# A change to a kernel

A Trainium2 kernel in raw Bass. Each change is traced through the code before it is run; then its result is given, and at the end why.

## The inputs

From the reference program:

~~~python
kernel_name = 'mk_recurrent_d1_jaxref_r8_343409'
_drawn_inputs = setup_inputs
def setup_inputs(seed: int=0):
    np.random.seed(seed)
    _w = jnp.asarray
    def _L0_attn_setup():
        import jax, jax.numpy as jnp
        import numpy as np
        D_MODEL, N_HEADS, N_KV, HEAD_DIM, D_LAT = (128, 8, 2, 128, 32)
        N_REP = N_HEADS // N_KV
        B, T = (2, 256)
        key = jax.random.key(seed)
        ks = jax.random.split(key, 8)
        s = lambda fan_in: 1.0 / np.sqrt(fan_in)
        return {'x': jax.random.normal(ks[0], (B, T, D_MODEL), jnp.float32), 'wq': jax.random.normal(ks[1], (D_MODEL, N_HEADS * HEAD_DIM), jnp.float32) * s(D_MODEL), 'wk_down': jax.random.normal(ks[2], (D_MODEL, N_KV * D_LAT), jnp.float32) * s(D_MODEL), 'wv_down': jax.random.normal(ks[3], (D_MODEL, N_KV * D_LAT), jnp.float32) * s(D_MODEL), 'wk_up': jax.random.normal(ks[4], (D_LAT, HEAD_DIM), jnp.float32) * s(D_LAT), 'wv_up': jax.random.normal(ks[5], (D_LAT, HEAD_DIM), jnp.float32) * s(D_LAT), 'wo': jax.random.normal(ks[6], (N_HEADS * HEAD_DIM, D_MODEL), jnp.float32) * s(N_HEADS * HEAD_DIM)}
    _L0_attn_in = _L0_attn_setup()
    def _L0_ffn_setup():
        import jax, jax.numpy as jnp
        import numpy as np
        B, S, H = (8, 512, 128)
        NAV = 128
        E = 8
        F = 2 * H
        key = jax.random.key(seed)
        ks = jax.random.split(key, 12)
        def w(k, shape, fan_in):
            return jax.random.normal(k, shape, dtype=jnp.float32) / np.sqrt(fan_in)
        return {'hidden_states': jax.random.normal(ks[0], (B, S, H), dtype=jnp.float32), 'Wp1': w(ks[1], (H, NAV), H), 'bp1': jnp.zeros((NAV,), jnp.float32), 'Wp2': w(ks[2], (NAV, E), NAV), 'bp2': jnp.zeros((E,), jnp.float32), 'W1': w(ks[3], (E, H, F), H), 'b1': jnp.zeros((E, F), jnp.float32), 'W2': w(ks[4], (E, F, H), F), 'b2': jnp.zeros((E, H), jnp.float32), 'Wo': w(ks[5], (H, H), H), 'bo': jnp.zeros((H,), jnp.float32)}
    _L0_ffn_in = _L0_ffn_setup()
    _d = {'L0_attn_x': _L0_attn_in['x'], 'L0_attn_wq': _L0_attn_in['wq'], 'L0_attn_wk_down': _L0_attn_in['wk_down'], 'L0_attn_wv_down': _L0_attn_in['wv_down'], 'L0_attn_wk_up': _L0_attn_in['wk_up'], 'L0_attn_wv_up': _L0_attn_in['wv_up'], 'L0_attn_wo': _L0_attn_in['wo'], 'L0_ffn_Wp1': _L0_ffn_in['Wp1'], 'L0_ffn_bp1': _L0_ffn_in['bp1'], 'L0_ffn_Wp2': _L0_ffn_in['Wp2'], 'L0_ffn_bp2': _L0_ffn_in['bp2'], 'L0_ffn_W1': _L0_ffn_in['W1'], 'L0_ffn_b1': _L0_ffn_in['b1'], 'L0_ffn_W2': _L0_ffn_in['W2'], 'L0_ffn_b2': _L0_ffn_in['b2'], 'L0_ffn_Wo': _L0_ffn_in['Wo'], 'L0_ffn_bo': _L0_ffn_in['bo']}
    _x0 = _d['L0_attn_x']
    _d['L0_attn_x'] = jax.random.normal(jax.random.fold_in(jax.random.key(seed), 1), (32, 256, 128), dtype=_x0.dtype)
    del _x0
    return _d
def setup_inputs(seed=0):
    import zlib
    import numpy as np
    out = dict(_drawn_inputs(seed))
    spreads = {'L0_ffn_bp1': (0.0, 0.778),
     'L0_ffn_bp2': (0.0, 0.504),
     'L0_ffn_b1': (0.0, 2.0),
     'L0_ffn_b2': (0.0, 0.8),
     'L0_ffn_bo': (0.0, 0.8)}
    factors = {}
    for name, (base, spread) in spreads.items():
        noise = np.random.default_rng([zlib.crc32(name.encode()), seed]).standard_normal(out[name].shape)
        drawn = base * np.exp(spread * noise) if base else spread * noise
        out[name] = jnp.asarray(drawn.astype(out[name].dtype))
    for name, factor in factors.items():
        out[name] = (out[name] * factor).astype(out[name].dtype)
    return out
~~~

## The kernel

This version passes the check below. Parts that the changes do not touch are left out, as marked.

~~~python
import concourse.bass as bass
from concourse import mybir
from contextlib import ExitStack
import numpy as np
def layernorm_mla_attention_times_routed_ffn_gate(
    nc, x, wq, wk_down, wv_down, wk_up, wv_up, wo,
    Wp1, bp1, Wp2, bp2, W1, b1, W2, b2, Wo, bo, out,
):
    f32, f32r, bf16, f16 = mybir.dt.float32, mybir.dt.float32r, mybir.dt.bfloat16, mybir.dt.float16
    i32, u32 = mybir.dt.int32, mybir.dt.uint32
    ALU, ACT, AX = mybir.AluOpType, mybir.ActivationFunctionType, mybir.AxisListType
    B, T, D = x.shape
    L = wk_up.shape[0]
    G = wk_down.shape[1] // L
    HD = wk_up.shape[1]
    H = wq.shape[1] // HD
    R = H // G
    E, _, F = W1.shape
    FB, TB = F // 128, T // 128
    VW = L + 1
    VP = 2 * L + 2
# ... lines 22 to 24 left out
    W1_AT, W2O_AT, B2O_AT, B1_AT = 0, F, 2 * F, 2 * F + D
    EW = B1_AT + FB
# ... lines 27 to 30 left out
    CYC = 4
    ctx = ExitStack()
    with ctx:
        def sb(name, shape, dt=f32):
            return ctx.enter_context(nc.sbuf_tensor(name, shape, dt))
        def sem(name):
            return ctx.enter_context(nc.semaphore(name))
        xnT_all = sb("xnT_all", [128, B, T])
        gate_all = sb("gate_all", [128, B, TB, D])
        v_all = sb("v_all", [128, B, TB, G, VP], f16)
        A = sb("A", [128, H * L])
        wkd = sb("wkd", [128, G * L])
        wvd = sb("wvd", [128, G * L])
        U = sb("U", [128, G, D])
        ident = sb("ident", [128, 128])
# ... lines 46 to 54 left out
        wsel = big[:, o:o + CYC * EW].rearrange("p (c w) -> p c w", c=CYC)
        o += CYC * EW
        hT = big[:, o:o + 2 * FB * T].rearrange("p (c f t) -> p c f t", c=2, f=FB)
# ... lines 58 to 64 left out
        wqT = flat[:, 2048:3072].rearrange("p (h d) -> p h d", h=H)
# ... lines 66 to 90 left out
        wvd_in = flat2[:, 5680:5744].rearrange("p (g l) -> p g l", g=G)
        wvd_rep = flat2[:, 5744:6000].rearrange("p (g r l) -> p g r l", g=G, r=R)
# ... lines 93 to 96 left out
        x_in = sb("x_in", [128, CYC, TB, D])
        xn = sb("xn", [128, CYC, TB, D])
        xT = sb("xT", [128, 2, T])
        stats = sb("stats", [128, 2, TB, 6])
        mv = sb("mv", [128, CYC, TB, 2])
        var_eps = sb("var_eps", [128, 2, TB])
        rstd = sb("rstd", [128, CYC, TB])
        xb = sb("xb", [128, 2, TB, D])
        zth = sb("zth", [128, CYC, TB, D])
        z, th = zth[:, 0:2, :, :], zth[:, 2:4, :, :]
# ... lines 107 to 112 left out
        m_row = sb("m_row", [H, T], f32r)
        v_w = sb("v_w", [128, CYC, TB, G, VP], f16)
        rden = sb("rden", [128, 2, TB, H])
        yn = xn[:, :, :, :].rearrange("p (c e) j d -> p c (e j d)", c=2).rearrange("p c (j h l) -> p c j h l", j=TB, h=H)
        yT = xT
        sg = xb
        res = zth
        bank = [ctx.enter_context(nc.psum_tensor(f"bank{i}", [128, 512], f32)) for i in range(8)]
        ld_router, ld_small, ld_wq, ld_w2 = sem("ld_router"), sem("ld_small"), sem("ld_wq"), sem("ld_w2")
        ld_wo, ld_w1 = sem("ld_wo"), sem("ld_w1")
        pool_set, pool_const = sem("pool_set"), sem("pool_const")
        dve_const = sem("dve_const")
        last_step = sem("last_step")
        small_T, small_cp = sem("small_T"), sem("small_cp")
        last_T, last_cp = sem("last_T"), sem("last_cp")
        nav_ps, nav_cp = sem("nav_ps"), sem("nav_cp")
        lg_ps, sel_step = sem("lg_ps"), sem("sel_step")
        selT_ps, sel_ready = sem("selT_ps"), sem("sel_ready")
        wqT_ps, wqT_cp = sem("wqT_ps"), sem("wqT_cp")
        w2T_ps, w2T_cp = sem("w2T_ps"), sem("w2T_cp")
        A_ps, U_ps, w2o_ps, b2o_ps = sem("A_ps"), sem("U_ps"), sem("w2o_ps"), sem("b2o_ps")
        A_cp, U_cp, tab_cp = sem("A_cp"), sem("U_cp"), sem("tab_cp")
        rep_ok, wvT_ps, wv_step, wvd_ps, wvd_ok = sem("rep_ok"), sem("wvT_ps"), sem("wv_step"), sem("wvd_ps"), sem("wvd_ok")
        bn_st, bn_ag = sem("bn_st"), sem("bn_ag")
        x1_ld = [sem(f"x1_ld{c}") for c in range(CYC)]
        eps_add, rstd_ok, xn_ok = sem("eps_add"), sem("rstd_ok"), sem("xn_ok")
        xT_ps, xT_ok, xT_kept, xb_ok = sem("xT_ps"), sem("xT_ok"), sem("xT_kept"), sem("xb_ok")
        wsel_ld = [sem(f"wsel_ld{c}") for c in range(CYC)]
        v_ps, v_hi_ok, v_kept, h_ps, h_ok, f2_ps, z_ok = (sem(n) for n in (
            "v_ps", "v_hi_ok", "v_kept", "h_ps", "h_ok", "f2_ps", "z_ok"))
        th_ok, gate_ok = sem("th_ok"), sem("gate_ok")
# ... lines 144 to 151 left out
        vw_ld = [sem(f"vw_ld{c}") for c in range(2)]
        pv_ps, rden_ok, yn_ok = sem("pv_ps"), sem("rden_ok"), sem("yn_ok")
        yT_ps, yT_ok, s_out, sg_ok, res_ok = (sem(n) for n in ("yT_ps", "yT_ok", "s_out", "sg_ok", "res_ok"))
        x2_ld = [sem(f"x2_ld{c}") for c in range(2)]
        out_st = [sem(f"out_st{c}") for c in range(2)]
        block = ctx.enter_context(nc.Block())
        Q_STACK_DMAS = R * 16
# ... lines 159 to 173 stand in the diff
            return b // n + (CYC // n) * w
        def count(eng, n, looped):
            return eng.snap(eng.to_reg(n)) if looped else n
        def remainder_of(t):
            return (lo_dve, (0, 1, 3).index(t) + 1) if t in (0, 1, 3) else (lo_pool, (2, 4, 5).index(t) + 1)
        PAIRS = (0, 2, 1, 3)
        def k_buf(b):
            return (b + 1) % CYC
        def live(b, looped):
            return looped or 0 <= b < B
        @block.sync
        def _(sp):
            ld = sp.dma_start
            ld(xlast, x[:, T - 1, :]).then_inc(ld_router, 16)
            ld(Wp1_sb, Wp1).then_inc(ld_router, 16)
            ld(bp1_sb, bp1.rearrange("(n o) -> n o", o=1)).then_inc(ld_router, 16)
            ld(Wp2_sb, Wp2).then_inc(ld_router, 16)
            ld(bp2_sb, bp2.rearrange("(o n) -> o n", o=1)).then_inc(ld_router, 16)
            ld(wup[:, 0, :], wk_up).then_inc(ld_small, 16)
            ld(wup[:, 1, :], wv_up).then_inc(ld_small, 16)
            ld(b1_sb, b1).then_inc(ld_small, 16)
# ... lines 195 to 210 stand in the diff
                    c = b % CYC
                    sp.wait_ge(ld_router, 80)
                    if b >= CYC:
                        sp.wait_ge(xn_ok, b + o - CYC + 1)
                    load_x(b, o, x1_ld, c)
                b = s - 1
                if live(b, looped):
                    c = b % CYC
                    if b == 0:
                        for q in (tab_cp, 7), (ld_w1, 48), (sel_ready, 1):
                            sp.wait_ge(*q)
                    expert = sp.value_load(sel_row[0:1, bass.ds(b + o, 1)], min_val=0, max_val=E - 1)
                    sp.wait_ge(ld_router, 80)
                    if b >= CYC:
                        sp.wait_ge(f2_ps, b + o - CYC + 1)
                        sp.wait_ge(h_ok, b + o - CYC + 1)
                        sp.wait_ge(xb_ok, b + o - CYC + 1)
                    sp.dma_start(wsel[:, c, :], table[:, bass.ds(expert, 1), :].rearrange("p o w -> p (o w)")).then_inc(wsel_ld[c], 16)
            run(sp, step1, LAGS1, FIRST1, lead=2)
            def step2(s, o, w, looped):
# ... lines 231 to 239 left out
                if s % 2 == 0 and live(pair, looped):
                    c = pair % CYC
                    made = count(sp, pair + o + 2, looped)
# ... lines 243 to 246 left out
                    for r in range(R):
                        if r == 2:
                            stack_max(1)
                        done = q_stacked[c // 2][r // 2]
# ... lines 251 to 256 left out
                if s % 2 == 1:
                    seqs = [b for b in (s - 2, s - 1) if live(b, looped)]
                    if seqs:
                        c, n = k_buf(seqs[0]), len(seqs)
                        made = count(sp, seqs[-1] + o + 1, looped)
# ... lines 262 to 299 left out
        def _(pool):
# ... lines 301 to 310 left out
            nc.gpsimd.tensor_copy(identb[:, :], ident[:, :]).then_inc(pool_const, 1)
            pool.wait_ge(last_step, 2)
            nc.gpsimd.tensor_scalar(rs_last, mv_last[:, 1:2], EPS, None, ALU.add).then_inc(last_step, 1)
            pool.wait_ge(last_step, 3)
            nc.gpsimd.tensor_tensor(rs_last, rs_last, neg_half[0:B, 0:1], ALU.pow).then_inc(last_step, 1)
            pool.wait_ge(ld_w1, 48)
            for r in range(R):
                last = nc.gpsimd.tensor_copy(wvd_rep[:, :, r, :], wvd_in)
            last.then_inc(rep_ok, 1)
            def step1(s, o, w, looped):
                b = s
                if live(b, looped):
                    c = b % CYC
                    made = count(pool, b + o + 1, looped)
                    pool.wait_ge(pool_const, 2)
                    pool.wait_ge(bn_ag, made)
                    nc.gpsimd.tensor_scalar(var_eps[:, b % 2, :], mv[:, c, :, 1], EPS, None, ALU.add).then_inc(eps_add, 1)
                    pool.wait_ge(eps_add, b + o + 1)
                    if b >= CYC:
                        pool.wait_ge(xn_ok, b + o - CYC + 1)
                    nc.gpsimd.tensor_tensor(rstd[:, c, :], var_eps[:, b % 2, :], neg_half[:, :], ALU.pow).then_inc(rstd_ok, 1)
                b = s - 4
                if live(b, looped):
                    c = b % CYC
                    pool.wait_ge(xn_ok, b + o + 1)
                    pool.wait_ge(wsel_ld[c], 16 * (uses(b, w, CYC) + 1))
                    if b >= 2:
                        pool.wait_ge(z_ok, b + o - 1)
# ... lines 339 to 345 stand in the diff
                    pool.wait_ge(pool_const, 2)
                    pool.wait_ge(exp_ok, made)
                    if t % 3 < 2:
                        upper = probs[:, t, :].rearrange("p (h q) -> p h q", h=2)[:, :, 0:128]
                        heads = 2
                    else:
                        upper = probs[:, t, :].rearrange("p (h q) -> p h q", h=R)
                        heads = R
                    nc.gpsimd.affine_select(out=upper, in_=upper, compare_op=ALU.is_ge, fill=0.0, base=0,
                                            pattern=[[0, heads], [1, 128]], channel_multiplier=-1).then_inc(causal_ok, 1)
                def remainder(b, t):
                    pool.wait_ge(p_hi_ok, PU * (b + o) + t + 1)
                    if b >= 2:
                        pool.wait_ge(pv_ps, H * TB * (b + o - 1))
                    nc.gpsimd.tensor_tensor(p_lo[:, b % 2, t, :], probs[:, t, :], p_hi[:, b % 2, t, :], ALU.subtract).then_inc(lo_pool, 1)
                if live(s - 5, looped):
                    cut(s - 5, PU - 3)
                    cut(s - 5, PU - 2)
                    remainder(s - 5, 2)
                    cut(s - 5, PU - 1)
                b = s - 7
                if live(b, looped):
                    pool.wait_ge(sg_ok, b + o + 1)
                    pool.wait_ge(x2_ld[b % CYC // 2], 16 * (uses(b, w, CYC) + 1))
                    if b >= CYC:
                        pool.wait_ge(out_st[b % CYC // 2], 16 * uses(b, w, CYC))
                    nc.gpsimd.tensor_tensor(res[:, b % CYC, :, :], sg[:, b % 2, :, :], x_in[:, b % CYC, :, :], ALU.add).then_inc(res_ok, 1)
                if live(s - 5, looped):
                    remainder(s - 5, PU - 2)
                    remainder(s - 5, PU - 1)
# ... lines 376 to 386 stand in the diff
            act.wait_ge(A_ps, 1)
            nc.scalar.mul(A[:, :], bank[0][:, 0:H * L], SCALE).then_inc(A_cp, 1)
            for i in range(4):
                act.wait_ge(w2o_ps, i + 1)
                nc.scalar.mul(table[:, 2 * i:2 * i + 2, W2O_AT:W2O_AT + F],
                              bank[2 + i][:, :].rearrange("p (e n) -> p e n", e=2), 0.3).then_inc(tab_cp, 1)
            def step1(s, o, w, looped):
                b = s - 3
                if live(b, looped):
                    if b == 0:
                        for q in (tab_cp, 7), (A_cp, 1), (U_cp, 1), (wvd_ok, 1), (selT_ps, 1):
                            act.wait_ge(*q)
                    act.wait_ge(xT_ok, b + o + 1)
                    nc.scalar.copy(xnT_all[:, bass.ds(b + o, 1), :].rearrange("p o t -> p (o t)"), xT[:, b % 2, :]).then_inc(xT_kept, 1)
                    act.wait_ge(v_ps, b + o + 1)
                    nc.scalar.copy(v_all[:, bass.ds(b + o, 1), :, :, 0:L].rearrange("p o j g l -> p (o j) g l"),
                                   bank[(1, 7)[b % 2]][:, 0:TB * G * L].rearrange("p (j g l) -> p j g l", j=TB, g=G)).then_inc(v_hi_ok, 1)
                b = s - 5
                if live(b, looped):
                    act.wait_ge(z_ok, b + o + 1)
                    if b >= 2:
                        act.wait_ge(gate_ok, b + o - 1)
                    nc.scalar.activation(th[:, b % 2, :, :], z[:, b % 2, :, :], ACT.Tanh, scale=0.5).then_inc(th_ok, 1)
                b = s - 3
                if live(b, looped):
                    if b >= 2:
                        act.wait_ge(f2_ps, b + o - 1)
                    act.wait_ge(wsel_ld[b % CYC], 16 * (uses(b, w, CYC) + 1))
                    act.wait_ge(h_ps, b + o + 1)
                    for f in range(FB):
# ... lines 417 to 423 stand in the diff
                        act.wait_ge(gate_ok, B)
                    if b >= 1:
                        done, n = remainder_of(t)
                        act.wait_ge(done, 3 * (b + o - 1) + n)
# ... lines 428 to 474 left out
                if live(b, looped):
                    act.wait_ge(yT_ps, b + o + 1)
                    if b >= 1:
                        act.wait_ge(s_out, b + o)
# ... lines 479 to 487 stand in the diff
            nc.vector.memset(k_stack[KR:KM, :, :, :].bitcast(f32), 1.0).then_inc(dve_const, 1)
            dve.wait_ge(ld_router, 80)
            nc.vector.bn_stats(st_last, xlast).then_inc(last_step, 1)
            dve.wait_ge(last_step, 1)
            nc.vector.bn_aggr(mv_last, st_last).then_inc(last_step, 1)
            dve.wait_ge(last_step, 4)
            nc.vector.tensor_scalar(xnlast, xlast, mv_last[:, 0:1], rs_last, ALU.subtract, ALU.mult).then_inc(last_step, 1)
            dve.wait_ge(last_T, 1)
            nc.vector.tensor_copy(lastT, bank[6][:, 32:32 + B]).then_inc(last_cp, 1)
            dve.wait_ge(small_T, 1)
            nc.vector.tensor_copy(wupT, bank[7][:, 32:96].rearrange("p (k l) -> p k l", k=2))
# ... lines 499 to 507 stand in the diff
            nc.vector.max(top8, logits).then_inc(sel_step, 1)
            dve.wait_ge(sel_step, 2)
            nc.vector.max_index(sel_idx[:, :], top8, logits).then_inc(sel_step, 1)
            dve.wait_ge(sel_step, 3)
# ... lines 512 to 517 stand in the diff
            dve.wait_ge(wv_step, 1)
            nc.vector.tensor_scalar(col_max, col_max, 1e-30, None, ALU.max).then_inc(wv_step, 1)
            dve.wait_ge(wv_step, 2)
            nc.vector.reciprocal(col_rcp, col_max).then_inc(wv_step, 1)
            dve.wait_ge(wv_step, 3)
            for g in range(G):
                last = nc.vector.tensor_scalar(wvdT[:, g, :], wvT[0:L, g, :], col_rcp[0:L, g:g + 1], None, ALU.mult)
# ... lines 525 to 598 stand in the diff
                        dve.wait_ge(pv_ps, H * TB * (b + o - 1))
                    dve.wait_ge(p_hi_ok, PU * (b + o) + t + 1)
                    nc.vector.tensor_tensor(p_lo[:, b % 2, t, :], probs[:, t, :], p_hi[:, b % 2, t, :], ALU.subtract).then_inc(lo_dve, 1)
                def maxima(b, u):
                    blk, pair = u // 4, PAIRS[u % 4]
# ... lines 604 to 622 left out
                for u in range(SU):
# ... lines 624 to 638 left out
                    if u == 7 and live(b, looped):
                        c = k_buf(b)
                        dve.wait_ge(k_hi_ok, b + o + 1)
                        nc.vector.tensor_tensor(k_parts[:, 1, c, :], bank[0][0:G * L, 0:T], k_parts[:, 0, c, :].bitcast(f32),
                                                ALU.subtract).then_inc(k_lo_ok, 1)
                    b = s - 7
                    if u == 2 and live(b, looped):
                        dve.wait_ge(s_out, b + o + 1)
                        if b >= 2:
                            dve.wait_ge(res_ok, b + o - 1)
# ... lines 649 to 658 stand in the diff
            tr(bank[7][:, 64:96], wup[:, 1, :], ident[0:L, 0:L])
            tr(bank[7][:, 96:96 + E], b2_sb, ident[0:E, 0:E])
            for f in range(FB):
                last = tr(bank[7][:, 104 + E * f:104 + E * f + E], b1_sb[:, 128 * f:128 * f + 128], ident[0:E, 0:E])
            last.then_inc(small_T, 1)
            pe.wait_ge(last_step, 5)
            tr(bank[6][:, 32:32 + B], xnlast, ident[0:B, 0:B]).then_inc(last_T, 1)
# ... lines 666 to 677 left out
            for i in range(E * FB):
                last = tr(bank[2 + i // 4][:, 128 * (i % 4):128 * (i % 4) + 128], W2_sb[:, i // FB, i % FB, :], ident[:, :])
                if i % 4 == 3:
                    last.then_inc(w2T_ps, 1)
            pe.wait_ge(sel_step, 4)
            mm(bank[6][0:1, 96:96 + B], selF, ident[0:B, 0:B], start=True, stop=True).then_inc(selT_ps, 1)
            pe.wait_ge(wqT_cp, 2)
            pe.wait_ge(tab_cp, 1)
            pe.wait_ge(rep_ok, 1)
            for g in range(G):
                last = tr(bank[7][:, 128 * g:128 * g + 128], wvd_rep[:, g, :, :].rearrange("p r l -> p (r l)"), ident[:, :])
            last.then_inc(wvT_ps, 1)
            for h in range(H):
                last = mm(bank[0][:, L * h:L * h + L], wqT[:, h, :], wupT[:, 0, :], start=True, stop=True)
            last.then_inc(A_ps, 1)
            pe.wait_ge(ld_wo, 48)
            for h in range(H):
                r, g = h % R, h // R
                last = mm(bank[1][L * r:L * r + L, D * g:D * g + D], wupT[:, 1, :], wo_sb[:, h, :], start=True, stop=True)
            last.then_inc(U_ps, 1)
            for i in range(E * FB):
                if i % 4 == 0:
                    pe.wait_ge(w2T_cp, i // 4 + 1)
# ... lines 701 to 706 stand in the diff
            last.then_inc(wvd_ps, 1)
            pe.wait_ge(wvd_ok, 1)
            pe.wait_ge(sel_ready, 1)
            for e in range(E):
                at = bank[6 + e // 4][:, 128 * (e % 4):128 * (e % 4) + 128]
                mm(at, b2rep[:, e, :], Wo_sb, start=True, stop=False)
# ... lines 713 to 763 stand in the diff
                def keys(b):
                    made = count(pe, b + o + 1, looped)
                    pe.wait_ge(pool_const, 2)
                    pe.wait_ge(q_lo_ok, made)
                    mm(bank[0][0:G * L, 0:T], wkd[:, :], xnT(b), start=True, stop=True).then_inc(k_ps, 1)
                def queries(b):
                    if b >= 4:
# ... lines 771 to 776 stand in the diff
                def transposed(b):
                    pe.wait_ge(yn_ok, TB * (b + o + 1))
                    if b >= 1:
                        pe.wait_ge(sg_ok, b + o)
                    for g in range(G):
                        for j in range(TB):
# ... lines 783 to 785 left out
                def projected(b):
                    pe.wait_ge(yT_ok, b + o + 1)
                    for j in range(TB):
                        for g in range(G):
                            last = mm(bank[7][:, D * j:D * j + D], yT[:, g, 128 * j:128 * j + 128], U[:, g, :], start=(g == 0), stop=(g == G - 1))
                    last.then_inc(s_out, 1)
                def scores(b, u):
                    c, blk, pair = b % CYC, u // 4, PAIRS[u % 4]
                    kc = k_buf(b)
                    if u in (0, 2):
# ... lines 796 to 801 stand in the diff
                    for i in range(2):
                        h = 2 * pair + i
                        mm(at[:, T * i:T * i + T], q_stack[0:KR, h % R, c, h // R, 128 * blk:128 * blk + 128], k_stack[0:KR, h // R, kc, :],
                           start=(i == 0), stop=False)
                    mm(at[:, :].rearrange("p (h k) -> p h k", h=2)[:, :, 128 * blk:128 * blk + 128], identb[:, :], causal[:, :, :],
                       start=False, stop=True).then_inc(s_ps, 1)
                def maxima_by_head(b):
# ... lines 809 to 813 left out
                    for j in range(TB):
                        last = tr(bank[0][0:H, 128 * j:128 * j + 128], neg_max[:, b % 2, j, :], ident[:, :])
                    last.then_inc(mT_ps, 1)
                def shifted(b, t):
# ... lines 818 to 823 stand in the diff
                    if kb == 0:
# ... lines 825 to 827 left out
                    mm(bank[4 + t % 2][:, :], k_stack[0:KM, g, k_buf(b), 128 * kb:128 * kb + 128], q, start=True, stop=True).then_inc(st_ps, 1)
                def weighted(b, blk, h):
                    c, g, r = b % 2, h // R, h % R
                    if g == 0 and r == 0:
                        if blk == 0:
# ... lines 833 to 838 stand in the diff
                    at = bank[(1, 6)[blk]][:, VW * h:VW * h + VW]
                    pieces = [(3 * g + r // 2, T * (r % 2) + 128 * blk, 0)]
                    if blk == 1:
                        pieces.append((3 * g + 2, 128 * r, 1))
                    for n, (t, off, kb) in enumerate(pieces):
                        v_lead, v_rest = v_w[:, b % CYC, kb, g, 0:VW], v_w[:, b % CYC, kb, g, VW:VW + L]
# ... lines 845 to 849 left out
                for u in range(SU):
# ... lines 851 to 864 left out
                    if u in (4, 7) and live(s - 5, looped):
                        g = (4, 7).index(u)
                        for blk in range(TB):
                            for r in range(R):
# ... lines 869 to 875 stand in the diff
def kernel(**inputs):
# ... lines 877 to 888 left out
~~~

## The check

Each version is built for the chip and then run in the instruction-level simulator with its race detector on. The run must end, and the outputs must be finite and agree with the reference within bounds. A version can fail by a data race, a semaphore race, a deadlock, NaN or inf, wrong values, a read of memory that it has not written, or a refusal by the build. The simulator fills memory that was never written with NaN and refuses most reads of bytes that still belong to an earlier tile.

## Change 1, to the kernel above

~~~diff
--- before.py
+++ after.py
@@ -159,15 +159,20 @@
         K_STACK_DMAS = 2 * G * 16
         x_v = x.rearrange("b (j p) d -> b p j d", p=128)
         out_v = out.rearrange("b (j p) d -> b p j d", p=128)
-        def run(eng, step, lags, first, lead=0):
+        def run(eng, step, lags, first, lead=0, begun=0, left=0):
             turns = (B - lead - first) // CYC
-            for s in range(first):
+            for s in range(begun, first):
                 step(s, 0, 0, False)
             with eng.Fori(0, turns) as i:
                 for s in range(first, first + CYC):
                     step(s, i * CYC, i, True)
-            for s in range(first + turns * CYC, B + lags):
+            for s in range(first + turns * CYC, B + lags - left):
                 step(s, 0, 0, False)
+        def join(step1, step2):
+            for k in range(JOINED):
+                step1(B + LAGS1 - JOINED + k, 0, 0, False)
+                step2(k, 0, 0, False)
+        JOINED = 5
         LAGS1, FIRST1 = 6, 10
         LAGS2, FIRST2 = 9, 10
         def uses(b, w, n):
@@ -195,16 +200,16 @@
             ld(b2_sb, b2).then_inc(ld_small, 16)
             ld(wq_sb, wq.rearrange("p (h d) -> p h d", h=H)).then_inc(ld_wq, 16)
             ld(W2_sb, W2.rearrange("e (f p) h -> p e f h", p=128)).then_inc(ld_w2, 16)
+            def load_x(b, o, done, c):
+                sp.dma_start(x_in[:, c, :, :], x_v[bass.ds(b + o, 1), :, :, :].rearrange("o p j d -> p (o j) d")).then_inc(done[c], 16)
+            load_x(0, 0, x1_ld, 0)
             ld(Wo_sb, Wo).then_inc(ld_wo, 16)
             ld(bo_sb, bo.rearrange("(o n) -> o n", o=1)).then_inc(ld_wo, 16)
             ld(wo_sb, wo.rearrange("(h p) o -> p h o", p=128)).then_inc(ld_wo, 16)
             ld(table[:, :, W1_AT:W1_AT + F], W1.rearrange("e p f -> p e f")).then_inc(ld_w1, 16)
             ld(wkd[:, :], wk_down).then_inc(ld_w1, 16)
             ld(wvd_in, wv_down.rearrange("p (g l) -> p g l", g=G)).then_inc(ld_w1, 16)
-            def load_x(b, o, done, c):
-                sp.dma_start(x_in[:, c, :, :], x_v[bass.ds(b + o, 1), :, :, :].rearrange("o p j d -> p (o j) d")).then_inc(done[c], 16)
-            for b in range(2):
-                load_x(b, 0, x1_ld, b)
+            load_x(1, 0, x1_ld, 1)
             def step1(s, o, w, looped):
                 b = s + 2
                 if live(b, looped):
@@ -339,7 +344,7 @@
                     for j in range(TB):
                         last = nc.gpsimd.tensor_tensor(xb[:, b % 2, j, :], xn[:, c, j, :], wsel[:, c, B2O_AT:B2O_AT + D], ALU.add)
                     last.then_inc(xb_ok, 1)
-            run(pool, step1, LAGS1, FIRST1)
+            run(pool, step1, LAGS1, FIRST1, left=JOINED)
             def step2(s, o, w, looped):
                 def cut(b, t):
                     made = count(pool, PU * (b + o) + t + 1, looped)
@@ -376,11 +381,15 @@
                 if live(s - 4, looped):
                     for t in range(PU - 3):
                         cut(s - 4, t)
-            run(pool, step2, LAGS2, FIRST2)
+            join(step1, step2)
+            run(pool, step2, LAGS2, FIRST2, begun=JOINED)
         @block.scalar
         def _(act):
             act.wait_ge(nav_ps, 1)
             nc.scalar.activation(navT, bank[6][:, 0:B], ACT.Gelu, bias=bp1_sb).then_inc(nav_cp, 1)
+            for i in range(2):
+                act.wait_ge(wqT_ps, i + 1)
+                nc.scalar.copy(wqT[:, 4 * i:4 * i + 4, :], bank[i][:, :].rearrange("p (h d) -> p h d", h=4)).then_inc(wqT_cp, 1)
             for i in range(4):
                 act.wait_ge(w2T_ps, i + 1)
                 nc.scalar.copy(flat[:, 512 * i:512 * i + 512], bank[2 + i][:, :]).then_inc(w2T_cp, 1)
@@ -417,7 +426,7 @@
                         last = nc.scalar.activation(hT[:, b % 2, f, :], bank[2 + b % 2][:, f * T:f * T + T], ACT.Gelu,
                                                     bias=wsel[:, b % CYC, B1_AT + f:B1_AT + f + 1])
                     last.then_inc(h_ok, 1)
-            run(act, step1, LAGS1, FIRST1)
+            run(act, step1, LAGS1, FIRST1, left=JOINED)
             def step2(s, o, w, looped):
                 def exponent(b, t):
                     if b == 0 and t == 0:
@@ -479,9 +488,69 @@
                     nc.scalar.copy(yT[:, :, :], bank[7][:, :].rearrange("p (g t) -> p g t", g=G)).then_inc(yT_ok, 1)
                 if live(s - 4, looped):
                     leading(s - 4, 1)
-            run(act, step2, LAGS2, FIRST2)
+            join(step1, step2)
+            run(act, step2, LAGS2, FIRST2, begun=JOINED)
         @block.vector
         def _(dve):
+            def step1(s, o, w, looped):
+                b = s
+                if live(b, looped):
+                    c = b % CYC
+                    dve.wait_ge(x1_ld[c], 16 * (uses(b, w, CYC) + 1))
+                    if b >= CYC:
+                        dve.wait_ge(eps_add, b + o - CYC + 1)
+                    made = count(dve, b + o + 1, looped)
+                    for j in range(TB):
+                        last = nc.vector.bn_stats(stats[:, b % 2, j, :], x_in[:, c, j, :])
+                    last.then_inc(bn_st, 1)
+                b = s - 5
+                if live(b, looped):
+                    dve.wait_ge(f2_ps, b + o + 1)
+                    dve.wait_ge(xb_ok, b + o + 1)
+                    if b >= 2:
+                        dve.wait_ge(gate_ok, b + o - 1)
+                    nc.vector.tensor_tensor(z[:, b % 2, :, :], bank[4 + b % 2][:, 0:TB * D].rearrange("p (j d) -> p j d", j=TB),
+                                            xb[:, b % 2, :, :], ALU.add).then_inc(z_ok, 1)
+                b = s
+                if live(b, looped):
+                    c = b % CYC
+                    dve.wait_ge(dve_const, 1)
+                    dve.wait_ge(bn_st, made)
+                    for j in range(TB):
+                        last = nc.vector.bn_aggr(mv[:, c, j, :], stats[:, b % 2, j, :])
+                    last.then_inc(bn_ag, 1)
+                b = s - 6
+                if live(b, looped):
+                    dve.wait_ge(th_ok, b + o + 1)
+                    nc.vector.scalar_tensor_tensor(out=gate_all[:, bass.ds(b + o, 1), :, :].rearrange("p o j d -> p (o j d)"),
+                                                   in0=th[:, b % 2, :, :].rearrange("p j d -> p (j d)"), scalar=1.0,
+                                                   in1=z[:, b % 2, :, :].rearrange("p j d -> p (j d)"),
+                                                   op0=ALU.add, op1=ALU.mult).then_inc(gate_ok, 1)
+                b = s - 2
+                if live(b, looped):
+                    dve.wait_ge(xT_ps, b + o + 1)
+                    if b >= 2:
+                        dve.wait_ge(h_ps, b + o - 1)
+                        dve.wait_ge(xT_kept, b + o - 1)
+                    nc.vector.tensor_copy(xT[:, b % 2, :], bank[(0, 6)[b % 2]][:, 0:T]).then_inc(xT_ok, 1)
+                b = s - 3
+                if live(b, looped):
+                    dve.wait_ge(v_hi_ok, b + o + 1)
+                    store = v_all[:, bass.ds(b + o, 1), :, :, :].rearrange("p o j g w -> p (o j) g w")
+                    nc.vector.tensor_tensor(store[:, :, :, VW:VW + L],
+                                            bank[(1, 7)[b % 2]][:, 0:TB * G * L].rearrange("p (j g l) -> p j g l", j=TB, g=G),
+                                            store[:, :, :, 0:L], ALU.subtract).then_inc(v_kept, 1)
+                b = s - 1
+                if live(b, looped):
+                    c = b % CYC
+                    dve.wait_ge(rstd_ok, b + o + 1)
+                    if b >= CYC:
+                        dve.wait_ge(xb_ok, b + o - CYC + 1)
+                        dve.wait_ge(xT_ps, b + o - CYC + 1)
+                    for j in range(TB):
+                        last = nc.vector.tensor_scalar(xn[:, c, j, :], x_in[:, c, j, :], mv[:, c, j, 0:1], rstd[:, c, j:j + 1],
+                                                       ALU.subtract, ALU.mult)
+                    last.then_inc(xn_ok, 1)
             nc.vector.memset(ones_row[:, :], 1.0)
             nc.vector.memset(v_all[:, :, :, :, L:VW], 1.0)
             nc.vector.memset(v_all[:, :, :, :, VP - 1:VP], 0.0)
@@ -499,9 +568,6 @@
             nc.vector.tensor_copy(b2rep, bank[7][:, 96:96 + E, None].to_broadcast([128, E, 128]))
             nc.vector.tensor_copy(table[:, :, B1_AT:B1_AT + FB],
                                   bank[7][:, 104:104 + E * FB].rearrange("p (f e) -> p e f", f=FB)).then_inc(tab_cp, 1)
-            for i in range(2):
-                dve.wait_ge(wqT_ps, i + 1)
-                nc.vector.tensor_copy(wqT[:, 4 * i:4 * i + 4, :], bank[i][:, :].rearrange("p (h d) -> p h d", h=4)).then_inc(wqT_cp, 1)
             dve.wait_ge(lg_ps, 1)
             nc.vector.tensor_copy(logits, bank[6][0:B, 64:64 + E]).then_inc(sel_step, 1)
             dve.wait_ge(sel_step, 1)
@@ -512,6 +578,7 @@
             nc.vector.tensor_copy(selF, sel_idx[:, 0:1]).then_inc(sel_step, 1)
             dve.wait_ge(selT_ps, 1)
             nc.vector.tensor_copy(sel_row[:, :], bank[6][0:1, 96:96 + B]).then_inc(sel_ready, 1)
+            step1(0, 0, 0, False)
             dve.wait_ge(wvT_ps, 1)
             wvT = bank[7][:, 0:G * 128].rearrange("p (g d) -> p g d", g=G)
             nc.vector.tensor_reduce(col_max, wvT, AX.X, ALU.max, apply_absolute_value=True).then_inc(wv_step, 1)
@@ -525,74 +592,17 @@
             last.then_inc(wv_step, 1)
             dve.wait_ge(wvd_ps, 1)
             nc.vector.tensor_copy(wvd[:, :], bank[7][:, 256:256 + G * L]).then_inc(wvd_ok, 1)
+            step1(1, 0, 0, False)
             dve.wait_ge(U_ps, 1)
             for g in range(G):
                 last = nc.vector.tensor_scalar(U[:, g, :], bank[1][:, D * g:D * g + D], col_max[:, g:g + 1], 0.5, ALU.mult, ALU.mult)
             last.then_inc(U_cp, 1)
+            step1(2, 0, 0, False)
             for i in range(2):
                 dve.wait_ge(b2o_ps, i + 1)
                 nc.vector.tensor_scalar(table[:, 4 * i:4 * i + 4, B2O_AT:B2O_AT + D],
                                         bank[6 + i][:, :].rearrange("p (e o) -> p e o", e=4), 0.3, None, ALU.mult).then_inc(tab_cp, 1)
-            def step1(s, o, w, looped):
-                b = s
-                if live(b, looped):
-                    c = b % CYC
-                    dve.wait_ge(x1_ld[c], 16 * (uses(b, w, CYC) + 1))
-                    if b >= CYC:
-                        dve.wait_ge(eps_add, b + o - CYC + 1)
-                    made = count(dve, b + o + 1, looped)
-                    for j in range(TB):
-                        last = nc.vector.bn_stats(stats[:, b % 2, j, :], x_in[:, c, j, :])
-                    last.then_inc(bn_st, 1)
-                b = s - 5
-                if live(b, looped):
-                    dve.wait_ge(f2_ps, b + o + 1)
-                    dve.wait_ge(xb_ok, b + o + 1)
-                    if b >= 2:
-                        dve.wait_ge(gate_ok, b + o - 1)
-                    nc.vector.tensor_tensor(z[:, b % 2, :, :], bank[4 + b % 2][:, 0:TB * D].rearrange("p (j d) -> p j d", j=TB),
-                                            xb[:, b % 2, :, :], ALU.add).then_inc(z_ok, 1)
-                b = s
-                if live(b, looped):
-                    c = b % CYC
-                    dve.wait_ge(dve_const, 1)
-                    dve.wait_ge(bn_st, made)
-                    for j in range(TB):
-                        last = nc.vector.bn_aggr(mv[:, c, j, :], stats[:, b % 2, j, :])
-                    last.then_inc(bn_ag, 1)
-                b = s - 6
-                if live(b, looped):
-                    dve.wait_ge(th_ok, b + o + 1)
-                    nc.vector.scalar_tensor_tensor(out=gate_all[:, bass.ds(b + o, 1), :, :].rearrange("p o j d -> p (o j d)"),
-                                                   in0=th[:, b % 2, :, :].rearrange("p j d -> p (j d)"), scalar=1.0,
-                                                   in1=z[:, b % 2, :, :].rearrange("p j d -> p (j d)"),
-                                                   op0=ALU.add, op1=ALU.mult).then_inc(gate_ok, 1)
-                b = s - 2
-                if live(b, looped):
-                    dve.wait_ge(xT_ps, b + o + 1)
-                    if b >= 2:
-                        dve.wait_ge(h_ps, b + o - 1)
-                        dve.wait_ge(xT_kept, b + o - 1)
-                    nc.vector.tensor_copy(xT[:, b % 2, :], bank[(0, 6)[b % 2]][:, 0:T]).then_inc(xT_ok, 1)
-                b = s - 3
-                if live(b, looped):
-                    dve.wait_ge(v_hi_ok, b + o + 1)
-                    store = v_all[:, bass.ds(b + o, 1), :, :, :].rearrange("p o j g w -> p (o j) g w")
-                    nc.vector.tensor_tensor(store[:, :, :, VW:VW + L],
-                                            bank[(1, 7)[b % 2]][:, 0:TB * G * L].rearrange("p (j g l) -> p j g l", j=TB, g=G),
-                                            store[:, :, :, 0:L], ALU.subtract).then_inc(v_kept, 1)
-                b = s - 1
-                if live(b, looped):
-                    c = b % CYC
-                    dve.wait_ge(rstd_ok, b + o + 1)
-                    if b >= CYC:
-                        dve.wait_ge(xb_ok, b + o - CYC + 1)
-                        dve.wait_ge(xT_ps, b + o - CYC + 1)
-                    for j in range(TB):
-                        last = nc.vector.tensor_scalar(xn[:, c, j, :], x_in[:, c, j, :], mv[:, c, j, 0:1], rstd[:, c, j:j + 1],
-                                                       ALU.subtract, ALU.mult)
-                    last.then_inc(xn_ok, 1)
-            run(dve, step1, LAGS1, FIRST1)
+            run(dve, step1, LAGS1, FIRST1, begun=3, left=JOINED)
             def step2(s, o, w, looped):
                 def remainder(b, t):
                     if b >= 2:
@@ -649,10 +659,47 @@
                         nc.vector.tensor_tensor(sg[:, b % 2, :, :], bank[7][:, 0:TB * D].rearrange("p (j d) -> p j d", j=TB),
                                                 gate_all[:, bass.ds(b + o, 1), :, :].rearrange("p o j d -> p (o j) d"),
                                                 ALU.mult).then_inc(sg_ok, 1)
-            run(dve, step2, LAGS2, FIRST2)
+            join(step1, step2)
+            run(dve, step2, LAGS2, FIRST2, begun=JOINED)
         @block.tensor
         def _(pe):
             mm, tr = nc.tensor.matmul, nc.tensor.transpose
+            def step1(s, o, w, looped):
+                b = s - 3
+                if live(b, looped):
+                    c = b % CYC
+                    pe.wait_ge(xT_ok, b + o + 1)
+                    if b >= 2:
+                        pe.wait_ge(v_kept, b + o - 1)
+                    for j in range(TB):
+                        last = mm(bank[(1, 7)[b % 2]][:, G * L * j:G * L * (j + 1)], xT[:, b % 2, 128 * j:128 * j + 128], wvd[:, :],
+                                  start=True, stop=True)
+                    last.then_inc(v_ps, 1)
+                    pe.wait_ge(wsel_ld[c], 16 * (uses(b, w, CYC) + 1))
+                    if b >= 2:
+                        pe.wait_ge(h_ok, b + o - 1)
+                    for f in range(FB):
+                        last = mm(bank[2 + b % 2][:, T * f:T * f + T], wsel[:, c, W1_AT + 128 * f:W1_AT + 128 * f + 128], xT[:, b % 2, :],
+                                  start=True, stop=True)
+                    last.then_inc(h_ps, 1)
+                b = s - 2
+                if live(b, looped):
+                    pe.wait_ge(xn_ok, b + o + 1)
+                    if b >= 2:
+                        pe.wait_ge(xT_ok, b + o - 1)
+                    for j in range(TB):
+                        last = tr(bank[(0, 6)[b % 2]][:, 128 * j:128 * j + 128], xn[:, b % CYC, j, :], ident[:, :])
+                    last.then_inc(xT_ps, 1)
+                b = s - 4
+                if live(b, looped):
+                    pe.wait_ge(h_ok, b + o + 1)
+                    if b >= 2:
+                        pe.wait_ge(z_ok, b + o - 1)
+                    for j in range(TB):
+                        for f in range(FB):
+                            last = mm(bank[4 + b % 2][:, D * j:D * j + D], hT[:, b % 2, f, 128 * j:128 * j + 128],
+                                      wsel[:, b % CYC, W2O_AT + D * f:W2O_AT + D * f + D], start=(f == 0), stop=(f == FB - 1))
+                    last.then_inc(f2_ps, 1)
             pe.wait_ge(pool_const, 2)
             pe.wait_ge(ld_small, 64)
             tr(bank[7][:, 32:64], wup[:, 0, :], ident[0:L, 0:L])
@@ -701,6 +748,8 @@
                 last = mm(bank[2 + i // 4][:, 128 * (i % 4):128 * (i % 4) + 128], W2T[:, i // FB, i % FB, :], Wo_sb, start=True, stop=True)
                 if i % 4 == 3:
                     last.then_inc(w2o_ps, 1)
+            pe.wait_ge(A_cp, 1)
+            step1(2, 0, 0, False)
             pe.wait_ge(wv_step, 4)
             for g in range(G):
                 last = tr(bank[7][:, 256 + L * g:256 + L * g + L], wvdT[:, g, :], ident[0:L, 0:L])
@@ -713,51 +762,10 @@
                 last = mm(at, ones_row[:, :], bo_sb, start=False, stop=True)
                 if e % 4 == 3:
                     last.then_inc(b2o_ps, 1)
-            pe.wait_ge(A_cp, 1)
             pe.wait_ge(U_cp, 1)
             pe.wait_ge(tab_cp, 7)
             pe.wait_ge(ld_w1, 48)
-            def step1(s, o, w, looped):
-                b = s - 3
-                if live(b, looped):
-                    c = b % CYC
-                    pe.wait_ge(xT_ok, b + o + 1)
-                    if b >= 2:
-                        pe.wait_ge(v_kept, b + o - 1)
-                    for j in range(TB):
-                        last = mm(bank[(1, 7)[b % 2]][:, G * L * j:G * L * (j + 1)], xT[:, b % 2, 128 * j:128 * j + 128], wvd[:, :],
-                                  start=True, stop=True)
-                    last.then_inc(v_ps, 1)
-                    pe.wait_ge(wsel_ld[c], 16 * (uses(b, w, CYC) + 1))
-                    if b >= 2:
-                        pe.wait_ge(h_ok, b + o - 1)
-                    for f in range(FB):
-                        last = mm(bank[2 + b % 2][:, T * f:T * f + T], wsel[:, c, W1_AT + 128 * f:W1_AT + 128 * f + 128], xT[:, b % 2, :],
-                                  start=True, stop=True)
-                    last.then_inc(h_ps, 1)
-                b = s - 2
-                if live(b, looped):
-                    pe.wait_ge(xn_ok, b + o + 1)
-                    if b >= 2:
-                        pe.wait_ge(xT_ok, b + o - 1)
-                    for j in range(TB):
-                        last = tr(bank[(0, 6)[b % 2]][:, 128 * j:128 * j + 128], xn[:, b % CYC, j, :], ident[:, :])
-                    last.then_inc(xT_ps, 1)
-                b = s - 4
-                if live(b, looped):
-                    pe.wait_ge(h_ok, b + o + 1)
-                    if b >= 2:
-                        pe.wait_ge(z_ok, b + o - 1)
-                    for j in range(TB):
-                        for f in range(FB):
-                            last = mm(bank[4 + b % 2][:, D * j:D * j + D], hT[:, b % 2, f, 128 * j:128 * j + 128],
-                                      wsel[:, b % CYC, W2O_AT + D * f:W2O_AT + D * f + D], start=(f == 0), stop=(f == FB - 1))
-                    last.then_inc(f2_ps, 1)
-            run(pe, step1, LAGS1, FIRST1)
-            pe.wait_ge(xT_kept, B)
-            pe.wait_ge(v_kept, B)
-            pe.wait_ge(h_ok, B)
-            pe.wait_ge(z_ok, B)
+            run(pe, step1, LAGS1, FIRST1, begun=3, left=JOINED)
             def step2(s, o, w, looped):
                 def xnT(b):
                     return xnT_all[:, bass.ds(b + o, 1), :].rearrange("p o t -> p (o t)")
@@ -771,6 +779,8 @@
                         pe.wait_ge(m_row_ok, b + o - 3)
                     elif b >= 1:
                         pe.wait_ge(k_lo_ok, b)
+                    else:
+                        pe.wait_ge(xT_kept, B - 1)
                     for g in range(G):
                         last = mm(bank[0][:, T * g:T * g + T], A[:, 128 * g:128 * g + 128], xnT(b), start=True, stop=True)
                     last.then_inc(q_ps, 1)
@@ -796,6 +806,8 @@
                         pe.wait_ge(q_stacked[c // 2][pair % 2], Q_STACK_DMAS * (uses(b, w, CYC) + 1))
                     if u == 0:
                         pe.wait_ge(k_stacked[kc // 2], K_STACK_DMAS * (uses(b + 1, w, CYC) + 1))
+                    if b == 0 and u == 0:
+                        pe.wait_ge(h_ok, B)
                     if SU * b + u >= 2:
                         pe.wait_ge(max_ok, SU * (b + o) + u - 1)
                     at = bank[2 + u % 2]
@@ -818,6 +830,8 @@
                     c, g, part = b % CYC, t // 3, t % 3
                     if part == 0:
                         pe.wait_ge(m_stacked[b % 2][g], 16 * (uses(b, w, 2) + 1))
+                    if b == 0 and t == 0:
+                        pe.wait_ge(z_ok, B)
                     if PU * b + t >= 2:
                         pe.wait_ge(exp_ok, PU * (b + o) + t - 1)
                     kb = part // 2
@@ -833,6 +847,8 @@
                             pe.wait_ge(vw_ld[b % CYC // 2], 16 * (uses(b, w, CYC) + 1))
                         if b >= 1:
                             pe.wait_ge(yn_ok, TB * (b + o) - 1 + blk)
+                        elif blk == 0:
+                            pe.wait_ge(v_kept, B)
                     if r % 2 == 0 and (blk == 0 or r == 0):
                         done, n = remainder_of(3 * g + (r // 2 if blk == 0 else 2))
                         pe.wait_ge(done, 3 * (b + o) + n)
@@ -869,7 +885,8 @@
                                 weighted(s - 5, blk, R * g + r)
                     if u == 5 and live(s, looped):
                         keys(s)
-            run(pe, step2, LAGS2, FIRST2)
+            join(step1, step2)
+            run(pe, step2, LAGS2, FIRST2, begun=JOINED)
 _INS = ["L0_attn_x", "L0_attn_wq", "L0_attn_wk_down", "L0_attn_wv_down", "L0_attn_wk_up", "L0_attn_wv_up", "L0_attn_wo",
         "L0_ffn_Wp1", "L0_ffn_bp1", "L0_ffn_Wp2", "L0_ffn_bp2", "L0_ffn_W1", "L0_ffn_b1", "L0_ffn_W2", "L0_ffn_b2",
         "L0_ffn_Wo", "L0_ffn_bo"]
~~~

### Trace

1. Hunks in order.
- `run` gains `begun` and `left`; `join` interleaves `step1(B + LAGS1 - 5 + k)` with `step2(k)`; `JOINED = 5`.
- SP: `load_x(0)` moves ahead of the Wo loads, `load_x(1)` behind the W1, wkd and wvd_in loads. Touches `x_in` slots 0 and 1, `x1_ld[0]`, `x1_ld[1]`.
- Pool: `run(..., left=JOINED)`, `join`, `run(..., begun=JOINED)`.
- ACT: the two `wqT` copies out of banks 0 and 1 (`wqT_ps`, `wqT_cp`) arrive after the Gelu; the same run/join change.
- DVE: `step1` is defined first; the `wqT` copies leave; `step1(0)` is called after `sel_ready`, `step1(1)` after `wvd_ok`, `step1(2)` after `U_cp`; then `begun=3, left=JOINED`.
- PE: `step1` is defined first; `wait_ge(A_cp, 1)` and `step1(2)` now stand between the w2o matmuls and `wait_ge(wv_step, 4)`; `begun=3`; the four blanket waits after phase 1 are split into waits inside queries, scores, shifted and weighted; join.

2. The trip counts of `run`. B = 32, CYC = 4, FIRST1 = 10, so turns = 22 // 4 = 5, the loop covers s = 10..29, and the tail covers 30..37 (B + 6 = 38). With left=5 the tail is 30, 31, 32. `join` calls step1 with 33 + k for k = 0..4, which is 33..37, and step2 with 0..4. The second `run` has begun=5, so 5..9, the loop, then 30..40. No step is skipped or repeated. `JOINED` is assigned after the `def join` but before any call, so the closure finds it. SP keeps lead=2: turns = 20 // 4 = 5, unchanged. Closed by the arithmetic.

3. SP loads. `load_x(0, 0, x1_ld, 0)` increments `x1_ld[0]` by 16 and the first DVE wait is `16 * (0 + 1)`. `load_x` is now defined before its first call. Slots 0 and 1 are different bytes with different semaphores, so the order between them does not matter. The total increments are unchanged. Closed.

4. ACT `wqT` copies. The source is `bank[i]`, a PSUM read, and the destination is SBUF, both legal for ScalarE. PE waits `wqT_cp` 2 before it reads `wqT` and before it overwrites bank 0 with the A products. The old place on DVE also put `wupT` before `wqT_cp`; PE reads `wupT` in the A matmuls. Is that write still ordered? DVE writes `wupT`, later does the `table` copy with `.then_inc(tab_cp, 1)`, and PE has `pe.wait_ge(tab_cp, 1)` before the A matmuls; left-out lines may hold a further increment. Nothing in the printed lines contradicts the order. ACT reaches these waits after `nav_ps`, and the PE lines around `wqT_ps` are left out, so that placement is not judged further.

5. DVE `step1(0)`. Live branch: only b = s = 0. It waits `x1_ld[0]` 16, runs `bn_stats` into `stats[:, 0]`, increments `bn_st`, waits `dve_const` 1 (incremented by the `k_stack` memset earlier on this queue) and `bn_st` 1, then increments `bn_ag`. The branch b = s - 1 gives -1, and `live` demands `0 <= b`, so no `xn` is written and `xn_ok` stays 0. It can complete.

6. DVE `step1(1)`. Branch b = 1: `bn_stats` and `bn_aggr`. Branch b = s - 1 = 0: `dve.wait_ge(rstd_ok, 1)`, then the `xn[:, 0]` write, `last.then_inc(xn_ok, 1)`. This is the first increment of `xn_ok`. Pool supplies `rstd_ok` 1 from its own step1(0) once `bn_ag` is 1. Before this call in DVE order stand `dve.wait_ge(wvd_ps, 1)` and the `wvd` copy with `wvd_ok`.

7. PE `step1(2)`. Branch b = s - 3 = -1: not live. Branch b = s - 2 = 0: live, and its first line is `pe.wait_ge(xn_ok, b + o + 1)`, that is `xn_ok >= 1`. Then the two transposes go to bank 0 columns 0..255, whose A products ACT has read by `A_cp` 1; that PSUM reuse is ordered. Branch b = s - 4 = -2: not live.

8. Who can satisfy `xn_ok >= 1` at that moment? The PE order is now: w2o matmuls; `pe.wait_ge(A_cp, 1)`; `step1(2)` with the wait on `xn_ok` 1; `pe.wait_ge(wv_step, 4)`; the two `wvdT` transposes into bank 7, `last.then_inc(wvd_ps, 1)`. The DVE order is: `step1(0)`; `wait_ge(wvT_ps, 1)`; the `wv_step` chain; `dve.wait_ge(wvd_ps, 1)`; `wvd` copy; `step1(1)` with the increment of `xn_ok`.
PE needs `xn_ok` = 1 before it can issue the transposes that raise `wvd_ps`. DVE needs `wvd_ps` = 1 before it can raise `xn_ok`. That is a cycle of two.

9. Could another increment break it? `xn_ok` is incremented in the printed code only in DVE's step1, branch s - 1. `wvd_ps` is incremented only after the `wvdT` transposes. Neither depends on a left-out line: both calls and both waits stand in the diff with their neighbours. Could PE issue past the wait? The Trainium skill's PSUM and TensorE pages allow only LDWEIGHTS to be pulled ahead, with matmuls in program order, and the wait itself stands earlier in PE's stream than the transposes. In the old order PE reached all of step1 after `wvd_ps`, `wvd_ok` and `b2o_ps`, so no cycle existed. The suspicion does not close: the engines stop here.

10. The remaining engines at that point. Pool has done step1(0), raised `rstd_ok` to 1, and in step1(1) waits for `bn_ag` 2, which DVE cannot give. ACT finishes its `table` scaling and waits on `tab_cp` 7 or `wvd_ok` in its step1(3). SP waits on `tab_cp` 7 for the first `wsel` load, and the last two `tab_cp` come from DVE's b2o lines. All wait behind PE and DVE.

11. Does a fault arise earlier? DVE `step1(2)` and PE's split waits lie after the stop. Before it, the new accesses are `x_in`, `stats`, `mv` slot 0, `var_eps`, `rstd` and `wqT`. Whether the setup views carved from other buffers overlap those is in left-out lines, and the allocations printed as separate `sb` tensors show no overlap.

12. The join, briefly. The first `queries(0)` writes bank 0 after `xT_kept` 31, which covers b = 30, the last even sequence held in bank 0; b = 31 uses bank 6. `scores` waits `h_ok` 32 for banks 2 and 3, `shifted` waits `z_ok` 32 for banks 4 and 5, and `weighted` waits `v_kept` 32 for bank 1 and, through the later b = 31 steps, bank 6. These look sound and are never reached.

13. Weighing. The cycle in steps 7 and 8 is certain on every schedule and is met during setup, before phase 1 proper. No earlier fault is shown by the printed lines. The forecast is a deadlock between PE waiting for `xn_ok` and DVE waiting for `wvd_ps`.

Verdict before the run: it deadlocks (chance of passing: 2 in 100).

### Result

The version deadlocked.

~~~text
DeadlockException: Deadlock detected!
simulate(): machine quiescent with 18 timeline(s) still parked — deadlock:
  Core 0: PE waits for DVE, DVE waits for PE.
  The program has branches, so an instruction said to be still to come may never run.
  Core 0: PE is stuck at I-4401 (Matmult, kernel.py:691): xn_ok (Sem144) is 0 and must be >= 1. DVE I-2987 (TensorScalarPtr, kernel.py:551) would add 1, but comes 7 instructions after I-2977, where DVE i
~~~

## Trying a fix

Steps 7 and 8 already found this fault. I-4401 is PE's transpose in `step1(2)`, with `xn_ok` at 0 below 1. I-2987 is DVE's `xn` write in `step1(1)`, 7 instructions after I-2977, likely the `wvd` copy behind `wvd_ps`. The message is cut there. A repair must let `wvd_ps` rise before PE waits for `xn_ok`.

~~~diff
--- before.py
+++ after.py
@@ -750,9 +750,9 @@
                     last.then_inc(w2o_ps, 1)
             pe.wait_ge(A_cp, 1)
-            step1(2, 0, 0, False)
             pe.wait_ge(wv_step, 4)
             for g in range(G):
                 last = tr(bank[7][:, 256 + L * g:256 + L * g + L], wvdT[:, g, :], ident[0:L, 0:L])
             last.then_inc(wvd_ps, 1)
+            step1(2, 0, 0, False)
             pe.wait_ge(wvd_ok, 1)
             pe.wait_ge(sel_ready, 1)
~~~

PE now raises `wvd_ps` first, DVE copies `wvd` and raises `xn_ok` in `step1(1)`, and PE then raises `xT_ps`, which DVE's `step1(2)` needs before the b2o copies. Neither DVE call waits for anything later in PE's stream. Bank 0 stays guarded by `A_cp`, and no count changes. The remaining risk is the join, which the deadlock hid: likely hazards there rest on buffer views and SP waits in left-out lines. Chance of passing: 84 in 100.

The patched version passed the check.

The run confirms that the new order clears the stall and that the join passes, though not on a chip. The patch cures the fault and gives up the early place of PE's `step1(2)` before the `wv_step` wait. "A repair must let `wvd_ps` rise" is too strong: by the code, DVE's `step1(1)` ahead of `dve.wait_ge(wvd_ps, 1)` would serve too. The reading of I-2977 rested on inference, the forecast's named risks on left-out lines.

## Why change 1 failed

The rule comes from the code and the message: a wait must not precede, on its own engine, the increment that its producer needs. In the original kernel, PE raised `wvd_ps` before any of step 1. A chip would hang too: each wait precedes the missing increment in its engine's own stream, and the Trainium skill's hang page lists unsatisfiable semaphore waits as a cause.

The trace in hindsight. Steps 7, 8 and 9 decided the case and hold. The recount agrees: turns 22 // 4 = 5, tail 30 to 32, join 33 to 37, and `tab_cp` 1 + 4 + 2 = 7. Step 12's reading of the join was not reached in the failing run; the patched version keeps those lines and passed in the simulator. Step 4 left the placement around `wqT_ps` unjudged, and step 11 left the carved buffers to left-out lines; the patched version keeps both as well, and the check found no fault in them.

To carry over. When pipeline steps are hoisted into setup code on several engines, list each hoisted wait with its producer's call, and check that nothing the producer waits for first, directly or through another engine, is issued by the waiting engine after that wait.
